# Input prefetch guard, skip-term schedule, weight set-up placement and batch-norm wait handling in a software-pipelined gated-convolution plus ternary-FFN kernel

A Trainium2 kernel in raw Bass, reviewed for correctness before it was run.

## The reference

~~~python
import numpy as np
import jax
import jax.numpy as jnp
def _softmax(x, axis=-1):
    return jax.nn.softmax(x, axis=axis)
def _gelu(x):
    return jax.nn.gelu(x, approximate=True)
def _silu(x):
    return jax.nn.silu(x)
def _sigmoid(x):
    return jax.nn.sigmoid(x)
def _layernorm(x, axis=-1, eps=1e-05):
    m = jnp.mean(x, axis=axis, keepdims=True)
    v = jnp.var(x, axis=axis, keepdims=True)
    return (x - m) / jnp.sqrt(v + eps)
def _scatter_add(tgt, idx, src, axis=0):
    return tgt.at[idx].add(src)
def _segment_sum(src, seg, n):
    return jax.ops.segment_sum(src, seg, n)
kernel_name = 'mk_xattn_ffn_d1_seqx_r8_071066'
def setup_inputs(seed: int=0):
    np.random.seed(seed)
    _w = jnp.asarray
    def _rec_inputs():
        import jax
        import jax.numpy as jnp
        _rk = jax.random.key(seed)
        x = -0.0002928 + 1 * jax.random.normal(jax.random.fold_in(_rk, 1), (16, 128, 256), jnp.float32)
        _lenS = 128 - jax.random.randint(jax.random.fold_in(_rk, 7), (16,), 0, max(1, 128 // 4) + 1, jnp.int32)
        _lenS2 = 128 - jax.random.randint(jax.random.fold_in(_rk, 8), (16,), 0, max(1, 128 // 4) + 1, jnp.int32)
        fside_S2_0 = -0.00337071 + 1.01897 * jax.random.normal(jax.random.fold_in(_rk, 11), (128,), jnp.float32)
        _ctx_2048P = jax.random.normal(jax.random.fold_in(_rk, 12), (16, 16, 256), jnp.float32)
        _ctx_2048c = jax.random.dirichlet(jax.random.fold_in(_rk, 512), 0.3 * jnp.ones((16,), jnp.float32), (16, 128))
        _ctx_2048t = jnp.einsum('bsk,bkd->bsd', _ctx_2048c, _ctx_2048P)
        _ctx_2048t = _ctx_2048t * jax.lax.rsqrt(jnp.mean(jnp.square(_ctx_2048t)) + 1e-12) * 0.953939
        ctx_2048 = 0.000675642 + 1.00031 * (_ctx_2048t + 0.3 * jax.random.normal(jax.random.fold_in(_rk, 612), (16, 128, 256), jnp.float32))
        return (x, fside_S2_0, ctx_2048)
    x, fside_S2_0, ctx_2048 = _rec_inputs()
    def _L0_xattn_setup():
        import jax, jax.numpy as jnp
        import numpy as np
        key = jax.random.key(seed)
        ks = jax.random.split(key, 5)
        B, D, L, NH = (2, 128, 256, 8)
        H = D // NH
        return {'v': jax.random.normal(ks[0], (B, D, L), jnp.float32), 'k': jax.random.normal(ks[1], (H, L), jnp.float32) * 0.1, 'bias': jax.random.normal(ks[2], (D,), jnp.float32), 'x1': jax.random.normal(ks[3], (B, D, L), jnp.float32), 'x2': jax.random.normal(ks[4], (B, D, L), jnp.float32), 'num_heads': NH}
    _L0_xattn_all = _L0_xattn_setup()
    _L0_xattn_in = {k: v for k, v in _L0_xattn_all.items() if k in ('k',)}
    del _L0_xattn_all
    def _L0_ffn_setup():
        import jax, jax.numpy as jnp
        import numpy as np
        D_MODEL = 256
        HIDDEN = 4 * D_MODEL
        B, S = (2, 512)
        def bit_linear(x, w, b):
            gamma_x = jnp.clip(jnp.max(jnp.abs(x), axis=-1, keepdims=True), 1e-05, None)
            scale_x = 127.0 / gamma_x
            x_dq = jnp.clip(jnp.round(x * scale_x), -128.0, 127.0) / scale_x
            x_ste = x + jax.lax.stop_gradient(x_dq - x)
            gamma_w = jnp.clip(jnp.mean(jnp.abs(w)), 1e-05, None)
            w_dq = jnp.clip(jnp.round(w / gamma_w), -1.0, 1.0) * gamma_w
            w_ste = w + jax.lax.stop_gradient(w_dq - w)
            return jnp.einsum('bsd,hd->bsh', x_ste, w_ste) + b
        key = jax.random.key(seed)
        ks = jax.random.split(key, 7)
        std = 0.02
        return {'x': jax.random.normal(ks[0], (B, S, D_MODEL), dtype=jnp.float32), 'gate_w': jax.random.normal(ks[1], (HIDDEN, D_MODEL), dtype=jnp.float32) * std, 'gate_b': jnp.zeros((HIDDEN,), dtype=jnp.float32), 'val_w': jax.random.normal(ks[2], (HIDDEN, D_MODEL), dtype=jnp.float32) * std, 'val_b': jnp.zeros((HIDDEN,), dtype=jnp.float32), 'out_w': jax.random.normal(ks[3], (D_MODEL, HIDDEN), dtype=jnp.float32) * std, 'out_b': jnp.zeros((D_MODEL,), dtype=jnp.float32)}
    _L0_ffn_all = _L0_ffn_setup()
    _L0_ffn_in = {k: v for k, v in _L0_ffn_all.items() if k in ('gate_w', 'gate_b', 'val_w', 'val_b', 'out_w', 'out_b')}
    del _L0_ffn_all
    return {'x': x, 'fside_S2_0': fside_S2_0, 'ctx_2048': ctx_2048, 'L0_xattn_k': _L0_xattn_in['k'], 'L0_ffn_gate_w': _L0_ffn_in['gate_w'], 'L0_ffn_gate_b': _L0_ffn_in['gate_b'], 'L0_ffn_val_w': _L0_ffn_in['val_w'], 'L0_ffn_val_b': _L0_ffn_in['val_b'], 'L0_ffn_out_w': _L0_ffn_in['out_w'], 'L0_ffn_out_b': _L0_ffn_in['out_b']}
def reference(x, fside_S2_0, ctx_2048, L0_xattn_k, L0_ffn_gate_w, L0_ffn_gate_b, L0_ffn_val_w, L0_ffn_val_b, L0_ffn_out_w, L0_ffn_out_b):
    import jax
    import jax.numpy as jnp
    def _L0_xattn_ref(v, k, bias, x1, x2, num_heads):
        import jax, jax.numpy as jnp
        import numpy as np
        B, D, L = v.shape
        H = D // num_heads
        fft_size = 2 * L
        vr = v.reshape(B, H, num_heads, L)
        x1r = x1.reshape(B, H, num_heads, L)
        x2r = x2.reshape(B, H, num_heads, L)
        kv = vr[:, :, :, None, :] * x2r[:, :, None, :, :]
        k_f = jnp.fft.rfft(k.astype(jnp.float32), n=fft_size)
        y = jnp.fft.irfft(jnp.fft.rfft(kv, n=fft_size) * k_f[None, :, None, None, :], n=fft_size)[..., :L]
        skip = bias.astype(jnp.float32).reshape(H, num_heads)[None, :, :, None, None]
        y = y + kv * skip
        out = jnp.einsum('bhijl,bhil->bhjl', y, x1r)
        return out.reshape(B, D, L)
    def _L0_ffn_ref(x, gate_w, gate_b, val_w, val_b, out_w, out_b):
        import jax, jax.numpy as jnp
        import numpy as np
        D_MODEL = 256
        HIDDEN = 4 * D_MODEL
        B, S = (2, 512)
        def bit_linear(x, w, b):
            gamma_x = jnp.clip(jnp.max(jnp.abs(x), axis=-1, keepdims=True), 1e-05, None)
            scale_x = 127.0 / gamma_x
            x_dq = jnp.clip(jnp.round(x * scale_x), -128.0, 127.0) / scale_x
            x_ste = x + jax.lax.stop_gradient(x_dq - x)
            gamma_w = jnp.clip(jnp.mean(jnp.abs(w)), 1e-05, None)
            w_dq = jnp.clip(jnp.round(w / gamma_w), -1.0, 1.0) * gamma_w
            w_ste = w + jax.lax.stop_gradient(w_dq - w)
            return jnp.einsum('bsd,hd->bsh', x_ste, w_ste) + b
        gate = jax.nn.silu(bit_linear(x, gate_w, gate_b))
        val = bit_linear(x, val_w, val_b)
        return bit_linear(gate * val, out_w, out_b)
    x = x + _L0_xattn_ref(_layernorm(x, axis=-1), L0_xattn_k, fside_S2_0, ctx_2048, ctx_2048, 8)
    x = x + _L0_ffn_ref(_layernorm(x, axis=-1), L0_ffn_gate_w, L0_ffn_gate_b, L0_ffn_val_w, L0_ffn_val_b, L0_ffn_out_w, L0_ffn_out_b)
    return x
_drawn_inputs = setup_inputs
def setup_inputs(seed=0):
    import zlib
    import numpy as np
    out = dict(_drawn_inputs(seed))
    spreads = {'L0_ffn_gate_b': (0.0, 0.8), 'L0_ffn_val_b': (0.0, 0.8), 'L0_ffn_out_b': (0.0, 0.422)}
    factors = {'L0_ffn_gate_w': 8.0, 'L0_ffn_val_w': 8.0, 'L0_ffn_out_w': 8.0}
    for name, (base, spread) in spreads.items():
        noise = np.random.default_rng([zlib.crc32(name.encode()), seed]).standard_normal(out[name].shape)
        drawn = base * np.exp(spread * noise) if base else spread * noise
        out[name] = jnp.asarray(drawn.astype(out[name].dtype))
    for name, factor in factors.items():
        out[name] = (out[name] * factor).astype(out[name].dtype)
    return out
~~~

## The kernel before

This version failed with a data race:

~~~text
RaceCondition: Single-core race (core 0)
WRITE(x_all) without proper synchronization with prior op WRITE(x_all) that updates inputs_in to 64, but this WRITE only waited on inputs_in >= 48. Both are SDMA packets (numbered per (queue, engine) ring, over the whole run, in the order their producers registered them): prior is packets on HWDGE queue of SP (qSPDynamicHW) engines 0,1,2,3,4,5,6,7,8,9,10,11,12,13,14,15 (#5 on engine 0); current is packets on HWDGE queue of SP (qSPDynamicHW) engines 0,1,2,3,4,5,6,7,8,9,10,11,12,13,14,15 (#8 on engine 0): same ring (engine 0), but no packet from #5 up to (not including) #8 carries DMB or WB, and [cut]
Prior Instruction I-58 :  SP DMACopy wait:S[inputs_in]>=48 out=[dt.float32@x_all_set+512:[[4096, 128], [1, 512]]] in=[dt.float32@in_x_set+512:[[4096, 128], [1, 512]]] queue=qSPDynamicHW mode=Copy oob_is_err=True cce_op=AluOpType.bypass single_packet=False ant_dge_precooked=True  update:S[inputs_in]+=16
Current Instruction I-62 :  SP DMACopy wait:S[inputs_in]>=48 out=[dt.float32@x_all_set+512:[[4096, 128], [1, 512]]] in=[dt.float32@in_x_set+512:[[4096, 128], [1, 512]]] queue=qSPDynamicHW mode=Copy oob_is_err=True cce_op=AluOpType.bypass single_packet=False ant_dge_precooked=True  update:S[inputs_in]+=16
~~~

~~~python
from contextlib import ExitStack
import concourse.bass as bass
from concourse import mybir
B, D, L = 16, 128, 256
NH = 8
TILES = D // NH
P = 128
HALVES = L // P
PAIRS = B * NH * NH
UNIT = 512
HIDDEN = 4 * L
HCH = HIDDEN // P
LN_EPS = 1e-5
CLIP = 1e-5
QMAX = 127.0
ROUND = float(3 << 22)
OFFSET = 0x3F80
ROUND_BITS = ROUND + OFFSET
FIRST = -3
LAST = TILES + 3
LOOP = (4, TILES - 4)
def build(nc, x_d, c_d, ct_d, toep_d, skip_d, gw_d, vw_d, ow_d, gb_d, vb_d, ob_d,
          ident_d, blocks_d, out_d):
    f32, bf16, i16 = mybir.dt.float32, mybir.dt.bfloat16, mybir.dt.int16
    ALU, ACT, AX = mybir.AluOpType, mybir.ActivationFunctionType, mybir.AxisListType
    ctx = ExitStack()
    with ctx:
        def sb(name, shape, dt=f32):
            return ctx.enter_context(nc.sbuf_tensor(name, shape, dt))
        def sem(name):
            return ctx.enter_context(nc.semaphore(name))
        x_all = sb("x_all", [P, TILES * L])
        c_all = sb("c_all", [P, TILES * L])
        ct_all = sb("ct_all", [P, TILES * L])
        skip_all = sb("skip_all", [P, TILES])
        toep = sb("toep", [P, 2, L])
        v = sb("v", [P, 2, L])
        vT = sb("vT", [P, 2, L])
        kv = sb("kv", [P, 2, HALVES * PAIRS])
        vc = sb("vc", [P, 2, L])
        skipsum = sb("skipsum", [P, 2, P])
        xn = sb("xn", [P, 2, L])
        xq = sb("xq", [P, 2, L])
        xqT = sb("xqT", [P, 2, L], bf16)
        aT = sb("aT", [P, 2, P], bf16)
        scales = sb("scales", [P, 2, 2])
        out_scale = sb("out_scale", [P, 2, 1])
        res = sb("res", [P, 2, L])
        prod = sb("prod", [P, HALVES * PAIRS])
        sum4 = sb("sum4", [P, HALVES * PAIRS // 2])
        sum2 = sb("sum2", [P, HALVES * PAIRS // 4])
        sum1 = sb("sum1", [P, L])
        term = sb("term", [P, 2, L])
        silu_g = sb("silu_g", [P, HIDDEN])
        hid = sb("hid", [P, HIDDEN])
        hq = sb("hq", [P, HIDDEN])
        hqT = sb("hqT", [P, HIDDEN], bf16)
        a_parts = sb("a_parts", [P, P], bf16)
        st1 = sb("st1", [P, 6])
        mv1 = sb("mv1", [P, 2, 2])
        ve1 = sb("ve1", [P, 2, 1])
        rstd1 = sb("rstd1", [P, 2, 1])
        st2 = sb("st2", [P, 6])
        mv2 = sb("mv2", [P, 2])
        ve2 = sb("ve2", [P, 1])
        rstd2 = sb("rstd2", [P, 1])
        xmax = sb("xmax", [P, 1])
        step_x = sb("step_x", [P, 1])
        inv_x = sb("inv_x", [P, 2, 1])
        rest = sb("rest", [P, 2])
        hmax = sb("hmax", [P, 1])
        range_h = sb("range_h", [P, 1])
        inv_h = sb("inv_h", [P, 1])
        quant_h = sb("quant_h", [P, 1])
        ident = sb("ident", [P, P])
        ident16 = sb("ident16", [P, P], bf16)
        ones = sb("ones", [P, P])
        blocks = sb("blocks", [P, P])
        minus_half = sb("minus_half", [P, 1])
        w_raw = sb("w_raw", [P, 3, 2 * HIDDEN])
        w_clip = sb("w_clip", [P, 2 * HIDDEN])
        w_round = sb("w_round", [P, 2 * HIDDEN])
        w_abs = sb("w_abs", [P, 2 * HIDDEN], bf16)
        w_t = sb("w_t", [P, 3, 2 * HIDDEN], bf16)
        w_sums = sb("w_sums", [P, 3])
        gam = sb("gam", [P, 3])
        inv_gam = sb("inv_gam", [P, 3])
        gam_out = sb("gam_out", [P, 1])
        bias_in = sb("bias_in", [P, 2 * HIDDEN])
        bias = sb("bias", [P, 2 * HIDDEN])
        bias_hi = sb("bias_hi", [P, 2 * HIDDEN], bf16)
        bias_rest = sb("bias_rest", [P, 2 * HIDDEN])
        bias_rows = sb("bias_rows", [P, 2 * HIDDEN], bf16)
        ob = sb("ob", [P, L])
        def bank(name):
            return ctx.enter_context(nc.psum_tensor(name, [P, UNIT], f32))
        y_bank = [bank("y_a"), bank("y_b"), bank("y_c")]
        Y_OF = (0, 1, 2, 0)
        g_bank, v_bank = bank("g_bank"), bank("v_bank")
        z_bank = bank("z_bank")
        mix_bank = bank("mix_bank")
        o_bank = bank("o_bank")
        z16 = z_bank[:, :].bitcast(bf16)
        zi16 = z_bank[:, :].bitcast(i16)
        o16 = o_bank[:, :].bitcast(bf16)
        oi16 = o_bank[:, :].bitcast(i16)
        xq16 = xq[:, :, :].rearrange("p u l -> p (u l)").bitcast(bf16)
        hq16 = hq[:, :].bitcast(bf16)
        consts_in = sem("consts_in")
        w_in = [sem(f"w_in{n}") for n in range(3)]
        bias_in_sem = sem("bias_in_sem")
        inputs_in = sem("inputs_in")
        toep_in = [sem("toep_in0"), sem("toep_in1")]
        stored = [sem("stored0"), sem("stored1")]
        setup_ready = sem("setup_ready")
        ident16_ready = sem("ident16_ready")
        wabs_done = sem("wabs_done")
        gam_in_psum = sem("gam_in_psum")
        setup_chain = sem("setup_chain")
        wround_done = sem("wround_done")
        wt_done = sem("wt_done")
        bias_ready = sem("bias_ready")
        ln1_chain = sem("ln1_chain")
        var1_ready = sem("var1_ready")
        rstd1_ready = sem("rstd1_ready")
        v_ready = sem("v_ready")
        vT_in_psum = sem("vT_in_psum")
        vT_ready = sem("vT_ready")
        kv_ready = sem("kv_ready")
        skip_ready = sem("skip_ready")
        y_ready = sem("y_ready")
        prod_done = sem("prod_done")
        sum4_done = sem("sum4_done")
        sum2_done = sem("sum2_done")
        sum1_ready = sem("sum1_ready")
        mix_in_psum = sem("mix_in_psum")
        mix_chain = sem("mix_chain")
        x2_ready = sem("x2_ready")
        ln2_chain = sem("ln2_chain")
        var2_ready = sem("var2_ready")
        rstd2_ready = sem("rstd2_ready")
        xn_ready = sem("xn_ready")
        xmax_ready = sem("xmax_ready")
        step_ready = sem("step_ready")
        inv_ready = sem("inv_ready")
        scales_ready = sem("scales_ready")
        split_chain = sem("split_chain")
        parts_ready = sem("parts_ready")
        xb_ready = sem("xb_ready")
        xq_ready = sem("xq_ready")
        xqT_in_psum = sem("xqT_in_psum")
        xqT_ready = sem("xqT_ready")
        gv_in_psum = sem("gv_in_psum")
        silu_done = sem("silu_done")
        hid_done = sem("hid_done")
        hscale_chain = sem("hscale_chain")
        quant_ready = sem("quant_ready")
        oscale_ready = sem("oscale_ready")
        hq_ready = sem("hq_ready")
        hqT_in_psum = sem("hqT_in_psum")
        hqT_ready = sem("hqT_ready")
        out_in_psum = sem("out_in_psum")
        res_ready = sem("res_ready")
        def wait(eng, s, n):
            if not isinstance(n, int) or n > 0:
                eng.wait_ge(s, n)
        def pipeline(eng, step):
            def peeled(ts):
                for t in ts:
                    step(t, t % 2, t // 2, lambda tile: 0 <= tile < TILES)
            peeled(range(FIRST, LOOP[0]))
            with eng.Fori(LOOP[0] // 2, LOOP[1] // 2) as g:
                for u in range(2):
                    step(2 * g + u, u, g, lambda tile: True)
            peeled(range(LOOP[1], LAST))
        def row(all_, t):
            return all_[:, bass.ts(t, L)]
        block = ctx.enter_context(nc.Block())
        @block.sync
        def _(sp):
            def load_pair(g):
                cols = bass.ts(g, 2 * L)
                if not isinstance(g, int) or g > 0:
                    sp.wait_ge(inputs_in, 48 * g)
                sp.dma_start(x_all[:, cols], x_d[:, cols]).then_inc(inputs_in, 16)
                sp.dma_start(ct_all[:, cols], ct_d[:, cols]).then_inc(inputs_in, 16)
                sp.dma_start(c_all[:, cols], c_d[:, cols]).then_inc(inputs_in, 16)
            def load_toep(t, u):
                sp.dma_start(toep[:, u, :], row(toep_d, t)).then_inc(toep_in[u], 16)
            load_pair(0)
            load_toep(0, 0)
            load_toep(1, 1)
            load_pair(1)
            def step(t, u, g, active):
                if active(t - 3):
                    sp.wait_ge(res_ready, t - 3 + 1)
                    sp.dma_start(row(out_d, t - 3), res[:, 1 - u, :]).then_inc(stored[1 - u], 16)
                if u == 0 and active(t + 4):
                    load_pair(g + 2)
                if active(t) and active(t + 2):
                    sp.wait_ge(y_ready, 4 * (t + 1))
                    load_toep(t + 2, u)
            pipeline(sp, step)
            for u in range(2):
                sp.wait_ge(stored[u], 16 * (TILES // 2))
        @block.gpsimd
        def _(pool):
            pool.memset(ones[:, :], 1.0)
            pool.memset(minus_half[:, :], -0.5)
            pool.memset(a_parts[:, :], 0.0)
            pool.memset(bias_in[:, :], 0.0)
            pool.memset(bias_rows[:, :], 0.0).then_inc(setup_ready, 1)
            pool.wait_ge(setup_ready, 1)
            for q in range(3):
                for n, b_d in enumerate((gb_d, vb_d)):
                    pool.dma_start(bias_in[32 * q:32 * q + 3, n * HIDDEN:(n + 1) * HIDDEN],
                                   b_d.partition_broadcast(3)).then_inc(bias_in_sem, 16)
            pool.wait_ge(consts_in, 16 * 4)
            def rstd(var, out, ready, done, n):
                wait(pool, ready, n)
                pool.tensor_tensor(out, var, minus_half[:, :], ALU.pow).then_inc(done, 1)
            def kv_half(t, u, half):
                pool.wait_ge(vT_ready, t + 1)
                wait(pool, y_ready, 4 * (t - 1))
                cols = ct_all[:, bass.ds(t * L + half * P, P)]
                o = kv[:, u, half * PAIRS:(half + 1) * PAIRS]
                pool.tensor_tensor(
                    o.rearrange("p (b i j) -> p b i j", i=NH, j=NH),
                    vT[:, u, half * P:(half + 1) * P].rearrange("p (b i) -> p b i", i=NH)
                    .unsqueeze(3).broadcast_to([P, B, NH, NH]),
                    cols.rearrange("p (b j) -> p b j", j=NH)
                    .unsqueeze(2).broadcast_to([P, B, NH, NH]),
                    ALU.mult).then_inc(kv_ready, 1)
            def add_half(t, half):
                pool.wait_ge(prod_done, 4 * t + 2 * (half + 1))
                wait(pool, sum2_done, t)
                src = prod[:, half * PAIRS:(half + 1) * PAIRS].rearrange("p (b s) -> p b s", b=B)
                o = sum4[:, half * PAIRS // 2:(half + 1) * PAIRS // 2]
                pool.tensor_tensor(o.rearrange("p (b s) -> p b s", b=B), src[:, :, 0:32],
                                   src[:, :, 32:64], ALU.add).then_inc(sum4_done, 1)
            def step(t, u, g, active):
                if active(t):
                    add_half(t, 0)
                if active(t + 2):
                    kv_half(t + 2, u, 0)
                if active(t - 1):
                    rstd(ve2[:, :], rstd2[:, :], var2_ready, rstd2_ready, t)
                if active(t + 2):
                    kv_half(t + 2, u, 1)
                    wait(pool, mix_in_psum, t + 1)
                    pool.tensor_tensor(vc[:, u, :], v[:, u, :], row(c_all, t + 2), ALU.mult)
                    pool.tensor_tensor(skipsum[:, u, :], blocks[:, :],
                                       skip_all[:, bass.ds(t + 2, 1)].broadcast_to([P, P]),
                                       ALU.mult).then_inc(skip_ready, 1)
                if active(t + 3):
                    rstd(ve1[:, 1 - u, :], rstd1[:, 1 - u, :], var1_ready, rstd1_ready, t + 4)
                if active(t - 1):
                    pool.wait_ge(xn_ready, t)
                    pool.tensor_tensor(row(x_all, t - 1), row(x_all, t - 1), ob[:, :],
                                       ALU.add).then_inc(xb_ready, 1)
                if active(t):
                    add_half(t, 1)
            pipeline(pool, step)
        @block.scalar
        def _(act):
            act.dma_start(ident[:, :], ident_d).then_inc(consts_in, 16)
            act.dma_start(blocks[:, :], blocks_d).then_inc(consts_in, 16)
            act.dma_start(skip_all[:, :], skip_d).then_inc(consts_in, 16)
            act.dma_start(ob[:, :], ob_d.partition_broadcast(P)).then_inc(consts_in, 16)
            for n, w_d in enumerate((gw_d, vw_d, ow_d)):
                act.dma_start(w_raw[:, n, :], w_d).then_inc(w_in[n], 16)
            act.wait_ge(consts_in, 16 * 4)
            act.activation(ident16[:, :], ident[:, :], ACT.Copy).then_inc(ident16_ready, 1)
            for n in range(3):
                act.wait_ge(w_in[n], 16)
                if n > 0:
                    act.wait_ge(wabs_done, n)
                act.activation(w_abs[:, :], w_raw[:, n, :], ACT.Abs,
                               accum_out=w_sums[:, n:n + 1]).then_inc(wabs_done, 1)
            def ternary(n):
                act.wait_ge(wround_done, n + 1)
                act.activation(w_t[:, n, :], w_round[:, :], ACT.Copy, bias=-ROUND)\
                   .then_inc(wt_done, 1)
            def silu(t, u, half):
                act.wait_ge(gv_in_psum, 2 * t + half + 1)
                act.wait_ge(scales_ready, t + 1)
                wait(act, hid_done, 2 * (t - 1) + half + 1)
                act.activation(silu_g[:, half * UNIT:(half + 1) * UNIT], g_bank[:, :], ACT.Silu,
                               scale=scales[:, u, 0:1]).then_inc(silu_done, 1)
            def step(t, u, g, active):
                if active(t - 2):
                    silu(t - 2, u, 0)
                if active(t - 3):
                    act.wait_ge(hqT_in_psum, t - 2)
                    wait(act, out_in_psum, t - 3)
                    act.activation(hqT[:, :], oi16[:, :], ACT.Copy, bias=-float(OFFSET))\
                       .then_inc(hqT_ready, 1)
                if active(t + 2):
                    act.wait_ge(vT_in_psum, t + 3)
                    wait(act, kv_ready, 2 * (t + 1))
                    act.activation(vT[:, u, :], z_bank[:, 0:L], ACT.Copy).then_inc(vT_ready, 1)
                if active(t - 2):
                    silu(t - 2, u, 1)
                if active(t - 1):
                    act.wait_ge(xn_ready, t)
                    act.wait_ge(inv_ready, t)
                    wait(act, xqT_in_psum, t - 2)
                    act.activation(xq[:, 1 - u, :], xn[:, 1 - u, :], ACT.Copy, bias=ROUND_BITS,
                                   scale=inv_x[:, 1 - u, :]).then_inc(xq_ready, 1)
                if active(t - 2):
                    act.wait_ge(quant_ready, t - 1)
                    wait(act, hqT_in_psum, t - 2)
                    act.activation(hq[:, :], hid[:, :], ACT.Copy, bias=ROUND_BITS,
                                   scale=quant_h[:, :]).then_inc(hq_ready, 1)
                if active(t - 1):
                    act.wait_ge(xqT_in_psum, t)
                    wait(act, gv_in_psum, 2 * (t - 2))
                    act.activation(xqT[:, 1 - u, :], zi16[:, 2 * L:3 * L], ACT.Copy,
                                   bias=-float(OFFSET))
                    act.activation(aT[:, 1 - u, :], z16[:, 3 * L:3 * L + P], ACT.Copy)\
                       .then_inc(xqT_ready, 1)
                if isinstance(t, int) and t in (-3, -2, -1):
                    ternary(t + 3)
            pipeline(act, step)
        @block.vector
        def _(dve):
            def stats1(t, u, g):
                dve.wait_ge(inputs_in, 48 * (g + 1))
                dve.wait_ge(setup_ready, 1)
                dve.bn_stats(st1[:, :], row(x_all, t)).then_inc(ln1_chain, 1)
                dve.wait_ge(ln1_chain, 2 * t + 1)
                wait(dve, v_ready, t - 1)
                dve.wait_ge(setup_ready, 1)
                dve.bn_aggr(mv1[:, u, :], st1[:, :]).then_inc(ln1_chain, 1)
                dve.wait_ge(ln1_chain, 2 * t + 2)
                dve.tensor_scalar(ve1[:, u, :], mv1[:, u, 1:2], LN_EPS, None, ALU.add)\
                   .then_inc(var1_ready, 1)
            def norm1(t, u):
                dve.wait_ge(rstd1_ready, t + 1)
                wait(dve, vT_in_psum, t - 1)
                wait(dve, skip_ready, t - 1)
                dve.tensor_scalar(v[:, u, :], row(x_all, t), mv1[:, u, 0:1], rstd1[:, u, :],
                                  ALU.subtract, ALU.mult).then_inc(v_ready, 1)
            def product(t, unit):
                half, part = unit // 2, unit % 2
                dve.wait_ge(y_ready, 4 * t + unit + 1)
                wait(dve, sum4_done, 2 * (t - 1) + half + 1)
                c = ct_all[:, bass.ds(t * L + half * P + part * P // 2, P // 2)]
                o = prod[:, unit * UNIT:(unit + 1) * UNIT]
                dve.tensor_tensor(
                    o.rearrange("p (s j) -> p s j", j=NH),
                    y_bank[Y_OF[unit]][:, :].rearrange("p (s j) -> p s j", j=NH),
                    c.unsqueeze(2).broadcast_to([P, P // 2, NH]),
                    ALU.mult).then_inc(prod_done, 1)
            def fold(t):
                dve.wait_ge(sum4_done, 2 * t + 2)
                s4 = sum4[:, :].rearrange("p (b s) -> p b s", s=32)
                s2 = sum2[:, :].rearrange("p (b s) -> p b s", s=16)
                dve.tensor_tensor(s2, s4[:, :, 0:16], s4[:, :, 16:32], ALU.add)\
                   .then_inc(sum2_done, 1)
                dve.wait_ge(sum2_done, t + 1)
                wait(dve, mix_in_psum, t)
                dve.tensor_tensor(sum1[:, :].rearrange("p (b s) -> p b s", s=8),
                                  s2[:, :, 0:8], s2[:, :, 8:16], ALU.add).then_inc(sum1_ready, 1)
            def mixed(t, u):
                dve.wait_ge(mix_in_psum, t + 1)
                dve.tensor_tensor(term[:, 0, :], mix_bank[:, L:2 * L], row(c_all, t), ALU.mult)\
                   .then_inc(mix_chain, 1)
                dve.wait_ge(mix_chain, 2 * t + 1)
                dve.tensor_tensor(term[:, 1, :], term[:, 0, :], row(x_all, t), ALU.add)\
                   .then_inc(mix_chain, 1)
                dve.wait_ge(mix_chain, 2 * t + 2)
                dve.tensor_tensor(row(x_all, t), mix_bank[:, 0:L], term[:, 1, :], ALU.add)\
                   .then_inc(x2_ready, 1)
                dve.wait_ge(x2_ready, t + 1)
                dve.wait_ge(setup_ready, 1)
                dve.bn_stats(st2[:, :], row(x_all, t)).then_inc(ln2_chain, 1)
                dve.wait_ge(ln2_chain, 2 * t + 1)
                dve.wait_ge(setup_ready, 1)
                dve.bn_aggr(mv2[:, :], st2[:, :]).then_inc(ln2_chain, 1)
                dve.wait_ge(ln2_chain, 2 * t + 2)
                dve.tensor_scalar(ve2[:, :], mv2[:, 1:2], LN_EPS, None, ALU.add)\
                   .then_inc(var2_ready, 1)
            def quant_x(t, u):
                dve.wait_ge(rstd2_ready, t + 1)
                wait(dve, xq_ready, t - 1)
                dve.tensor_scalar(xn[:, u, :], row(x_all, t), mv2[:, 0:1], rstd2[:, :],
                                  ALU.subtract, ALU.mult).then_inc(xn_ready, 1)
                dve.wait_ge(xn_ready, t + 1)
                dve.tensor_reduce(xmax[:, :], xn[:, u, :], AX.X, ALU.max,
                                  apply_absolute_value=True).then_inc(xmax_ready, 1)
                dve.wait_ge(xmax_ready, t + 1)
                dve.tensor_scalar(step_x[:, :], xmax[:, :], CLIP, 1.0 / QMAX, ALU.max, ALU.mult)\
                   .then_inc(step_ready, 1)
                dve.wait_ge(step_ready, t + 1)
                dve.reciprocal(inv_x[:, u, :], step_x[:, :]).then_inc(inv_ready, 1)
                wait(dve, oscale_ready, t - 1)
                dve.tensor_scalar(scales[:, u, :], gam[:, 0:2], step_x[:, :], None, ALU.mult)\
                   .then_inc(scales_ready, 1)
                dve.wait_ge(inv_ready, t + 1)
                wait(dve, xqT_in_psum, t)
                cols = a_parts[:, :].rearrange("p (q s) -> p q s", s=32)
                dve.tensor_copy(cols[:, 0:3, 0], inv_x[:, u, :].broadcast_to([P, 3]))\
                   .then_inc(split_chain, 1)
                dve.wait_ge(split_chain, 4 * t + 1)
                dve.tensor_tensor(rest[:, 0:1], inv_x[:, u, :], a_parts[:, 0:1], ALU.subtract)\
                   .then_inc(split_chain, 1)
                dve.wait_ge(split_chain, 4 * t + 2)
                dve.tensor_copy(cols[:, 0:3, 1], rest[:, 0:1].broadcast_to([P, 3]))\
                   .then_inc(split_chain, 1)
                dve.wait_ge(split_chain, 4 * t + 3)
                dve.tensor_tensor(rest[:, 1:2], rest[:, 0:1], a_parts[:, 1:2], ALU.subtract)\
                   .then_inc(split_chain, 1)
                dve.wait_ge(split_chain, 4 * t + 4)
                dve.tensor_copy(cols[:, 0:3, 2], rest[:, 1:2].broadcast_to([P, 3]))\
                   .then_inc(parts_ready, 1)
            def hidden(t, half):
                dve.wait_ge(silu_done, 2 * t + half + 1)
                wait(dve, hq_ready, t)
                cols = slice(half * UNIT, (half + 1) * UNIT)
                dve.tensor_tensor(hid[:, cols], v_bank[:, :], silu_g[:, cols], ALU.mult)\
                   .then_inc(hid_done, 1)
            def quant_hidden(t, u):
                dve.wait_ge(hid_done, 2 * t + 2)
                dve.tensor_reduce(hmax[:, :], hid[:, :], AX.X, ALU.max,
                                  apply_absolute_value=True).then_inc(hscale_chain, 1)
                dve.wait_ge(hscale_chain, 3 * t + 1)
                dve.tensor_scalar(range_h[:, :], hmax[:, :], scales[:, u, 1:2], CLIP,
                                  ALU.mult, ALU.max).then_inc(hscale_chain, 1)
                dve.wait_ge(hscale_chain, 3 * t + 2)
                dve.reciprocal(inv_h[:, :], range_h[:, :]).then_inc(hscale_chain, 1)
                dve.wait_ge(hscale_chain, 3 * t + 3)
                dve.tensor_scalar(quant_h[:, :], inv_h[:, :], scales[:, u, 1:2], QMAX,
                                  ALU.mult, ALU.mult).then_inc(quant_ready, 1)
                wait(dve, res_ready, t - 1)
                dve.tensor_scalar(out_scale[:, u, :], range_h[:, :], gam_out[:, :], None,
                                  ALU.mult).then_inc(oscale_ready, 1)
            def result(t, u, g):
                dve.wait_ge(out_in_psum, t + 1)
                dve.wait_ge(oscale_ready, t + 1)
                dve.wait_ge(xb_ready, t + 1)
                wait(dve, stored[u], 16 * g)
                dve.scalar_tensor_tensor(res[:, u, :], o_bank[:, 0:L], out_scale[:, u, :],
                                         row(x_all, t), ALU.mult, ALU.add).then_inc(res_ready, 1)
            def set_up():
                count = [0]
                def then(ins):
                    count[0] += 1
                    ins.then_inc(setup_chain, 1)
                    dve.wait_ge(setup_chain, count[0])
                dve.wait_ge(gam_in_psum, 1)
                then(dve.tensor_scalar(gam[:, :], o_bank[:, 0:3], 1.0 / (L * HIDDEN), CLIP,
                                       ALU.mult, ALU.max))
                then(dve.reciprocal(inv_gam[:, :], gam[:, :]))
                then(dve.tensor_scalar(gam_out[:, :], gam[:, 2:3], 1.0 / QMAX, None, ALU.mult))
                for n in range(3):
                    wait(dve, wt_done, n)
                    then(dve.tensor_scalar(w_clip[:, :], w_raw[:, n, :], inv_gam[:, n:n + 1], 1.0,
                                           ALU.mult, ALU.min))
                    dve.tensor_scalar(w_round[:, :], w_clip[:, :], -1.0, ROUND, ALU.max, ALU.add)\
                       .then_inc(wround_done, 1)
                    dve.wait_ge(wround_done, n + 1)
                dve.wait_ge(bias_in_sem, 16 * 6)
                dve.wait_ge(setup_ready, 1)
                for n in range(2):
                    cols = slice(n * HIDDEN, (n + 1) * HIDDEN)
                    then(dve.tensor_scalar(bias[:, cols], bias_in[:, cols], inv_gam[:, n:n + 1],
                                           None, ALU.mult))
                then(dve.tensor_copy(bias_hi[:, :], bias[:, :]))
                then(dve.tensor_copy(bias_rows[0:32, :], bias_hi[0:32, :]))
                then(dve.tensor_tensor(bias_rest[:, :], bias[:, :], bias_hi[:, :], ALU.subtract))
                then(dve.tensor_copy(bias_hi[:, :], bias_rest[:, :]))
                then(dve.tensor_copy(bias_rows[32:64, :], bias_hi[32:64, :]))
                then(dve.tensor_tensor(bias[:, :], bias_rest[:, :], bias_hi[:, :], ALU.subtract))
                dve.tensor_copy(bias_rows[64:96, :], bias[64:96, :]).then_inc(bias_ready, 1)
            def step(t, u, g, active):
                if active(t):
                    product(t, 0)
                if active(t - 2):
                    hidden(t - 2, 0)
                if active(t):
                    product(t, 1)
                if active(t + 3):
                    stats1(t + 3, 1 - u, g + 1 + u)
                if active(t - 1):
                    mixed(t - 1, 1 - u)
                if active(t):
                    product(t, 2)
                if active(t - 1):
                    quant_x(t - 1, 1 - u)
                if active(t - 2):
                    hidden(t - 2, 1)
                    quant_hidden(t - 2, u)
                if active(t - 3):
                    result(t - 3, 1 - u, g - 2 + u)
                if active(t):
                    product(t, 3)
                    fold(t)
                if active(t + 3):
                    norm1(t + 3, 1 - u)
                if isinstance(t, int) and t == -2:
                    set_up()
            pipeline(dve, step)
        @block.tensor
        def _(pe):
            pe.wait_ge(consts_in, 16 * 4)
            pe.wait_ge(ident16_ready, 1)
            pe.wait_ge(setup_ready, 1)
            def conv(t, u, g, unit):
                half, part = unit // 2, unit % 2
                if unit == 0:
                    pe.wait_ge(toep_in[u], 16 * (g + 1))
                if part == 0:
                    pe.wait_ge(kv_ready, 2 * t + 1 + half)
                wait(pe, prod_done, 4 * t + (1 if unit == 3 else 0))
                bank_ = y_bank[Y_OF[unit]]
                k = kv[:, u, :].rearrange("p (m s) -> p m s", m=HALVES)
                cols = slice(part * UNIT, (part + 1) * UNIT)
                if half == 1:
                    pe.matmul(bank_[:, :], toep[:, u, P:2 * P], k[:, 0, cols],
                              start=True, stop=False)
                pe.matmul(bank_[:, :], toep[:, u, 0:P], k[:, half, cols],
                          start=(half == 0), stop=True).then_inc(y_ready, 1)
            def transpose_v(t, u):
                pe.wait_ge(v_ready, t + 1)
                wait(pe, xqT_ready, t - 3)
                wait(pe, vT_ready, t)
                for half in range(HALVES):
                    mm = pe.transpose(z_bank[:, half * P:(half + 1) * P],
                                      v[:, u, half * P:(half + 1) * P], ident[:, :])
                mm.then_inc(vT_in_psum, 1)
            def mix(t, u):
                pe.wait_ge(sum1_ready, t + 1)
                pe.wait_ge(skip_ready, t + 1)
                wait(pe, x2_ready, t)
                for half in range(HALVES):
                    pe.transpose(mix_bank[:, half * P:(half + 1) * P],
                                 sum1[:, half * P:(half + 1) * P], ident[:, :])
                pe.matmul(mix_bank[:, L:2 * L], skipsum[:, u, :], vc[:, u, :],
                          start=True, stop=True).then_inc(mix_in_psum, 1)
            def transpose_xq(t, u, vt_count):
                pe.wait_ge(xq_ready, t + 1)
                pe.wait_ge(parts_ready, t + 1)
                wait(pe, vT_ready, vt_count)
                wait(pe, xqT_ready, t)
                for half in range(HALVES):
                    first = 2 * (u * L + half * P)
                    pe.transpose(z16[:, 2 * L + half * P:2 * L + (half + 1) * P],
                                 xq16[:, first:first + 2 * P:2], ident16[:, :])
                pe.transpose(z16[:, 3 * L:3 * L + P], a_parts[:, :], ident16[:, :])\
                  .then_inc(xqT_in_psum, 1)
            def gate_val(t, u, half):
                pe.wait_ge(xqT_ready, t + 1)
                wait(pe, silu_done, 2 * t + half)
                wait(pe, hid_done, 2 * t + half)
                for n, bank_ in enumerate((g_bank, v_bank)):
                    for c in range(HALVES):
                        first = c * HIDDEN + half * UNIT
                        pe.matmul(bank_[:, :], xqT[:, u, c * P:(c + 1) * P],
                                  w_t[:, n, first:first + UNIT], start=(c == 0), stop=False)
                    first = n * HIDDEN + half * UNIT
                    mm = pe.matmul(bank_[:, :], aT[:, u, :], bias_rows[:, first:first + UNIT],
                                   start=False, stop=True)
                mm.then_inc(gv_in_psum, 1)
            def transpose_hq(t):
                pe.wait_ge(hq_ready, t + 1)
                wait(pe, res_ready, t)
                for c in range(HCH):
                    mm = pe.transpose(o16[:, c * P:(c + 1) * P],
                                      hq16[:, 2 * c * P:2 * (c + 1) * P:2], ident16[:, :])
                mm.then_inc(hqT_in_psum, 1)
            def project(t):
                pe.wait_ge(hqT_ready, t + 1)
                for c in range(HCH):
                    mm = pe.matmul(o_bank[:, 0:L], hqT[:, c * P:(c + 1) * P],
                                   w_t[:, 2, c * L:(c + 1) * L],
                                   start=(c == 0), stop=(c == HCH - 1))
                mm.then_inc(out_in_psum, 1)
            def step(t, u, g, active):
                if active(t):
                    conv(t, u, g, 0)
                if active(t - 2):
                    if isinstance(t, int) and t == 2:
                        pe.wait_ge(wt_done, 3)
                        pe.wait_ge(bias_ready, 1)
                    gate_val(t - 2, u, 0)
                if active(t):
                    conv(t, u, g, 1)
                if active(t - 3):
                    transpose_hq(t - 3)
                if active(t + 2):
                    transpose_v(t + 2, u)
                if active(t - 1):
                    mix(t - 1, 1 - u)
                if active(t):
                    conv(t, u, g, 2)
                if active(t - 2):
                    gate_val(t - 2, u, 1)
                if active(t - 3):
                    project(t - 3)
                if active(t):
                    conv(t, u, g, 3)
                if active(t - 1):
                    transpose_xq(t - 1, 1 - u, t + 3 if active(t + 2) else TILES)
                if isinstance(t, int) and t == -2:
                    pe.wait_ge(wabs_done, 3)
                    pe.matmul(o_bank[:, 0:3], ones[:, :], w_sums[:, :], start=True, stop=True)\
                      .then_inc(gam_in_psum, 1)
            pipeline(pe, step)
def kernel(x, fside_S2_0, ctx_2048, L0_xattn_k, L0_ffn_gate_w, L0_ffn_gate_b, L0_ffn_val_w,
           L0_ffn_val_b, L0_ffn_out_w, L0_ffn_out_b):
    import numpy as np
    import concourse.bacc as bacc
    from concourse.bass_utils import run_bass_kernel_spmd
    def rows(a):
        a = np.asarray(a).reshape(B, TILES, NH, L)
        return np.ascontiguousarray(a.transpose(0, 2, 1, 3).reshape(P, TILES * L))
    def columns(a):
        a = np.asarray(a).reshape(B, TILES, NH, HALVES, P)
        return np.ascontiguousarray(a.transpose(4, 1, 3, 0, 2).reshape(P, TILES * L))
    def weights(w):
        w = np.asarray(w)
        n = w.shape[0]
        return np.ascontiguousarray(w.reshape(n, -1, P).transpose(2, 1, 0).reshape(P, -1))
    def toeplitz(k):
        k = np.asarray(k)
        padded = np.concatenate([np.zeros((TILES, P), k.dtype), k], axis=1)
        shifted = np.lib.stride_tricks.sliding_window_view(padded, L, axis=1)[:, P:0:-1]
        return np.ascontiguousarray(shifted.transpose(1, 0, 2).reshape(P, TILES * L))
    skip = np.asarray(fside_S2_0).reshape(TILES, NH)
    arrays = {
        "x": rows(x), "c": rows(ctx_2048), "ct": columns(ctx_2048),
        "toep": toeplitz(L0_xattn_k),
        "skip": np.ascontiguousarray(np.tile(skip.T, (B, 1))),
        "gw": weights(L0_ffn_gate_w), "vw": weights(L0_ffn_val_w), "ow": weights(L0_ffn_out_w),
        "gb": np.asarray(L0_ffn_gate_b), "vb": np.asarray(L0_ffn_val_b),
        "ob": np.asarray(L0_ffn_out_b),
        "ident": np.eye(P, dtype=np.float32),
        "blocks": np.kron(np.eye(B, dtype=np.float32), np.ones((NH, NH), np.float32)),
    }
    nc = bacc.Bacc("TRN2", target_bir_lowering=False, num_devices=1)
    arrays = {f"in_{n}": a for n, a in arrays.items()}
    args = [nc.dram_tensor(n, a.shape, mybir.dt.from_np(a.dtype), kind="ExternalInput").ap()
            for n, a in arrays.items()]
    out = nc.dram_tensor("out", (P, TILES * L), mybir.dt.float32, kind="ExternalOutput").ap()
    build(nc, *args, out)
    r = run_bass_kernel_spmd(nc, [arrays], core_ids=[0])
    got = r.results[0]["out"].reshape(B, NH, TILES, L)
    return np.ascontiguousarray(got.transpose(0, 2, 1, 3).reshape(B, D, L))
~~~

## The change

The kernel runs 16 tiles through a hand-synchronised five-engine pipeline: layernorm, Toeplitz convolution of pairwise products, mixing, a second layernorm, then a quantised gated FFN. This revision loads each pair of input tiles exactly once by letting the steady prefetch start only at tile 0. It computes the skip-term operands one step later, for tile t+1, and splits weight and bias preparation over steps -1 and 0, so that no engine waits on work queued behind itself. A one-word memset on the vector engine now takes the waits in front of each `bn_stats` and `bn_aggr`.

~~~diff
--- before.py
+++ after.py
@@ -55,8 +55,9 @@
         hid = sb("hid", [P, HIDDEN])
         hq = sb("hq", [P, HIDDEN])
         hqT = sb("hqT", [P, HIDDEN], bf16)
         a_parts = sb("a_parts", [P, P], bf16)
+        gate_word = sb("gate_word", [1, 1])
         st1 = sb("st1", [P, 6])
         mv1 = sb("mv1", [P, 2, 2])
         ve1 = sb("ve1", [P, 2, 1])
         rstd1 = sb("rstd1", [P, 2, 1])
@@ -194,9 +195,9 @@
             def step(t, u, g, active):
                 if active(t - 3):
                     sp.wait_ge(res_ready, t - 3 + 1)
                     sp.dma_start(row(out_d, t - 3), res[:, 1 - u, :]).then_inc(stored[1 - u], 16)
-                if u == 0 and active(t + 4):
+                if u == 0 and active(t) and active(t + 4):
                     load_pair(g + 2)
                 if active(t) and active(t + 2):
                     sp.wait_ge(y_ready, 4 * (t + 1))
                     load_toep(t + 2, u)
@@ -246,12 +247,15 @@
                 if active(t - 1):
                     rstd(ve2[:, :], rstd2[:, :], var2_ready, rstd2_ready, t)
                 if active(t + 2):
                     kv_half(t + 2, u, 1)
-                    wait(pool, mix_in_psum, t + 1)
-                    pool.tensor_tensor(vc[:, u, :], v[:, u, :], row(c_all, t + 2), ALU.mult)
-                    pool.tensor_tensor(skipsum[:, u, :], blocks[:, :],
-                                       skip_all[:, bass.ds(t + 2, 1)].broadcast_to([P, P]),
+                if active(t + 1):
+                    wait(pool, mix_in_psum, t)
+                    pool.wait_ge(v_ready, t + 2)
+                    pool.tensor_tensor(vc[:, 1 - u, :], v[:, 1 - u, :], row(c_all, t + 1),
+                                       ALU.mult)
+                    pool.tensor_tensor(skipsum[:, 1 - u, :], blocks[:, :],
+                                       skip_all[:, bass.ds(t + 1, 1)].broadcast_to([P, P]),
                                        ALU.mult).then_inc(skip_ready, 1)
                 if active(t + 3):
                     rstd(ve1[:, 1 - u, :], rstd1[:, 1 - u, :], var1_ready, rstd1_ready, t + 4)
                 if active(t - 1):
@@ -318,20 +322,25 @@
                     act.activation(xqT[:, 1 - u, :], zi16[:, 2 * L:3 * L], ACT.Copy,
                                    bias=-float(OFFSET))
                     act.activation(aT[:, 1 - u, :], z16[:, 3 * L:3 * L + P], ACT.Copy)\
                        .then_inc(xqT_ready, 1)
-                if isinstance(t, int) and t in (-3, -2, -1):
-                    ternary(t + 3)
+                if isinstance(t, int) and t == -1:
+                    ternary(0)
+                if isinstance(t, int) and t == 0:
+                    ternary(1)
+                    ternary(2)
             pipeline(act, step)
         @block.vector
         def _(dve):
+            def carry_waits():
+                dve.memset(gate_word[:, :], 0.0)
             def stats1(t, u, g):
                 dve.wait_ge(inputs_in, 48 * (g + 1))
-                dve.wait_ge(setup_ready, 1)
+                carry_waits()
                 dve.bn_stats(st1[:, :], row(x_all, t)).then_inc(ln1_chain, 1)
                 dve.wait_ge(ln1_chain, 2 * t + 1)
                 wait(dve, v_ready, t - 1)
-                dve.wait_ge(setup_ready, 1)
+                carry_waits()
                 dve.bn_aggr(mv1[:, u, :], st1[:, :]).then_inc(ln1_chain, 1)
                 dve.wait_ge(ln1_chain, 2 * t + 2)
                 dve.tensor_scalar(ve1[:, u, :], mv1[:, u, 1:2], LN_EPS, None, ALU.add)\
                    .then_inc(var1_ready, 1)
@@ -372,12 +381,12 @@
                 dve.wait_ge(mix_chain, 2 * t + 2)
                 dve.tensor_tensor(row(x_all, t), mix_bank[:, 0:L], term[:, 1, :], ALU.add)\
                    .then_inc(x2_ready, 1)
                 dve.wait_ge(x2_ready, t + 1)
-                dve.wait_ge(setup_ready, 1)
+                carry_waits()
                 dve.bn_stats(st2[:, :], row(x_all, t)).then_inc(ln2_chain, 1)
                 dve.wait_ge(ln2_chain, 2 * t + 1)
-                dve.wait_ge(setup_ready, 1)
+                carry_waits()
                 dve.bn_aggr(mv2[:, :], st2[:, :]).then_inc(ln2_chain, 1)
                 dve.wait_ge(ln2_chain, 2 * t + 2)
                 dve.tensor_scalar(ve2[:, :], mv2[:, 1:2], LN_EPS, None, ALU.add)\
                    .then_inc(var2_ready, 1)
@@ -441,26 +450,28 @@
                 dve.wait_ge(xb_ready, t + 1)
                 wait(dve, stored[u], 16 * g)
                 dve.scalar_tensor_tensor(res[:, u, :], o_bank[:, 0:L], out_scale[:, u, :],
                                          row(x_all, t), ALU.mult, ALU.add).then_inc(res_ready, 1)
-            def set_up():
-                count = [0]
-                def then(ins):
-                    count[0] += 1
-                    ins.then_inc(setup_chain, 1)
-                    dve.wait_ge(setup_chain, count[0])
+            count = [0]
+            def then(ins):
+                count[0] += 1
+                ins.then_inc(setup_chain, 1)
+                dve.wait_ge(setup_chain, count[0])
+            def weight_scales():
                 dve.wait_ge(gam_in_psum, 1)
                 then(dve.tensor_scalar(gam[:, :], o_bank[:, 0:3], 1.0 / (L * HIDDEN), CLIP,
                                        ALU.mult, ALU.max))
                 then(dve.reciprocal(inv_gam[:, :], gam[:, :]))
                 then(dve.tensor_scalar(gam_out[:, :], gam[:, 2:3], 1.0 / QMAX, None, ALU.mult))
-                for n in range(3):
+            def ternary_weights(ns):
+                for n in ns:
                     wait(dve, wt_done, n)
                     then(dve.tensor_scalar(w_clip[:, :], w_raw[:, n, :], inv_gam[:, n:n + 1], 1.0,
                                            ALU.mult, ALU.min))
                     dve.tensor_scalar(w_round[:, :], w_clip[:, :], -1.0, ROUND, ALU.max, ALU.add)\
                        .then_inc(wround_done, 1)
                     dve.wait_ge(wround_done, n + 1)
+            def split_bias():
                 dve.wait_ge(bias_in_sem, 16 * 6)
                 dve.wait_ge(setup_ready, 1)
                 for n in range(2):
                     cols = slice(n * HIDDEN, (n + 1) * HIDDEN)
@@ -497,10 +508,14 @@
                     product(t, 3)
                     fold(t)
                 if active(t + 3):
                     norm1(t + 3, 1 - u)
-                if isinstance(t, int) and t == -2:
-                    set_up()
+                if isinstance(t, int) and t == -1:
+                    weight_scales()
+                    ternary_weights([0])
+                if isinstance(t, int) and t == 0:
+                    ternary_weights([1, 2])
+                    split_bias()
             pipeline(dve, step)
         @block.tensor
         def _(pe):
             pe.wait_ge(consts_in, 16 * 4)
~~~

## The check

The check is the build for the chip, then a run in the instruction-level simulator with its race detector on. The run must end, and the outputs must be finite and agree with the reference within bounds. The ways it can end:

A. it passes
B. a data race: two accesses to the same memory (SBUF, PSUM or DRAM) that nothing orders, a PSUM bank conflict among them
C. a semaphore race: a wait that different increments can meet, or an increment or clear that is not ordered with a wait and can change what the wait sees
D. deadlock or hang: instructions wait on each other for ever, whether the build finds the cycle, the simulator stops, or the run times out
E. NaN or inf turns up in an output or on the way
F. wrong values: finite, but they differ from the reference by more than the check allows
G. a read of memory that was never written or still holds another tile's data, or an access out of bounds
H. the build refuses the kernel: no space, an operand or instruction that the hardware rules do not allow, or a check of the builder such as low-precision accumulation
I. the chip stops the program with an error

## The review, before the run

**Input loads.** `if u == 0 and active(t) and active(t + 4)` drops the t=-2 call that repeated `load_pair(1)`. Pairs 0 and 1 are explicit, t=0 and t=2 load pairs 2 and 3, the loop (g=2..5) loads 4..7, and t=12 loads none. Each pair is written once. Pair g waits for `inputs_in >= 48*g`, so only three increments are open at a time and every wait is a full total. `stats1(t+3)` waits on pair g+1+u, the right pair for both parities. Pool never waits on `inputs_in`, but its reads of `ct_all` and `c_all` follow `vT_ready` or `v_ready`, which follow the DVE wait.

**Skip operands.** Pool step t writes slot `1 - u` for tile t+1 after `mix_in_psum >= t`. That means mix(t-1), the previous reader of the slot, is done. `v_ready >= t+2` covers v of tile t+1. `skip_ready` reaches t+2 at step t. `norm1(t+3)` asks for exactly t+2 before overwriting that v slot, and mix(t-1) asks for t. Safe. Tile 15 is produced at t=14.

**Deadlock, steady step.**
- - conv(t,0..3) needs only the Toeplitz load, older kv, older products and product(t,0).
- gate_val(t-2,1) needs silu half 0 and hidden half 0, both early in step t.
- project(t-3) needs hqT, whose transposes come earlier in PE order.
- - So `y_ready` reaches 4t+4 and Pool passes `kv_half(t+2, 0)`, then rstd2, `kv_half(t+2, 1)`, skip and rstd1.
- quant_x follows rstd2; xb, xq and transpose_xq follow quant_x; the last add follows product(t,3), and fold and norm1 follow the last add. No edge points backwards.

**Deadlock, prologue.** At t=-1, norm1(2) needs `skip_ready` 1, which Pool step -1 gives. `weight_scales` needs `gam_in_psum`, issued by PE at t=-2. `ternary(0)` sits after vT(1) on ACT. At t=0 the DVE needs `wt_done` 2, which `ternary(1)` gives after vT(2); that depends on v_ready 3 from step -1. PE asks for `wt_done` 3 and `bias_ready` only at t=2. No cycle.

**Epilogue.** `vt_count` becomes 16, mix(15) finds `skip_ready` 16, and the final `stored` waits are 128 each. All are reached.

**PSUM.** z_bank is shared by transpose_v and transpose_xq: the first waits for `xqT_ready` t-1, the second for `vT_ready` t+3. y banks wait on `prod_done` 4t, or 4t+1 for the reused bank 0. g and v banks wait on `silu_done` and `hid_done`; o_bank on `hqT_ready`, then `res_ready`; mix_bank on `x2_ready`. These serialise each bank, which the Trainium skill's PSUM page requires between engines. Accumulation groups do not overlap inside a bank.

**Same-engine hazards.** The Trainium skill's VectorE page says the pipeline drain does not make a read-after-write safe. The statistics, scale, split and set-up chains all wait on their own semaphores.

**Least trusted place.** `dve.memset(gate_word[:, :], 0.0)` carries no increment and is repeated four times per step. Each pair of memsets has a `bn_stats` or `bn_aggr` between them whose increment is waited on before the next memset, so in-order completion orders them. The xqT/aT and vc/skipsum pairs rely on the same rule. `bn_stats` follows the memset in one queue, so it inherits the wait. Removing the `setup_ready` waits is harmless: `split_bias` still waits on it before a_parts is first touched by DVE, and the rstd path orders it too.

**Space.** About 203 KiB per partition; the new word adds almost nothing against roughly 208 KiB.

**Numerics.** The low half of ROUND+0x3F80+q is a normal bf16, exact through the transpose. Bias parts (3×3) reproduce bias·inv_x/gam. The Toeplitz indexing k[c-p], the layouts and the folds over i match the reference. Rounding ties may flip rarely, with small effect.

**Uninitialised reads.** a_parts, bias_in and bias_rows are zeroed first; every PSUM range read has been written.

Chances: A 72, B 11, C 2, D 4, E 2, F 4, G 1, H 3, I 1.

Forecast: A

## The result

The version passed the check.

## Why

**Input loads.** The earlier run decides this place. There I-58 and I-62 both wrote `x_all_set+512` after the same wait, `S[inputs_in]>=48`. Column 512 is pair 1.

In the old code the first came from the explicit `load_pair(1)`. The second came from step t=-2, where u=0, g=-1 and `load_pair(g + 2)` is `load_pair(1)` again, because `active(t + 4)` is `active(2)`. With `if u == 0 and active(t) and active(t + 4)` the calls are t=0 and t=2 for pairs 2 and 3, then the loop for pairs 4 to 7. Each pair is written once, so `inputs_in` ends pair g at exactly 48·(g+1), the value `stats1` waits for. The duplicate would also have let later `stats1` waits pass one pair early (not run).

**Skip operands.** Pool at step t now writes tile t+1 after `wait(pool, mix_in_psum, t)`. That count means `mix(t-1)`, the last reader of slot `1 - u`, has finished. `pool.wait_ge(v_ready, t + 2)` covers v of tile t+1. `norm1(t+3)` reuses that v slot and waits for `skip_ready` t+2, which Pool gives in the same step.

The old line waited for `mix_in_psum` t+1. At t=0 that is `mix(0)`, which needs `fold(0)`. `fold(0)` needs `sum4_done` 2, and `add_half(0, 1)` stands later in the same Pool step. Read from the code, that is a deadlock (not run, since the race stopped the old version first).

A lag of one more step would also fail. `norm1(t+3)` in DVE step t would need Pool step t+1, which begins by waiting on products of DVE step t+1 (not run).

**Weight set-up.** In the old order ACT stood at `ternary(0)` at the end of step -3, with `vT(0)` behind it in step -2. DVE stood at `norm1(1)` in step -2, with `set_up` behind it. `norm1(1)` waits for `rstd1_ready` 2. Pool gives that only after `kv_half(0, 0)`, which waits for `vT_ready` 1 from ACT. That is a cycle by reading (not run).

Now `ternary(0)` follows `vT(1)` on ACT at t=-1, and `weight_scales` follows `norm1(2)` on DVE at t=-1. At t=0, `ternary(1)` follows `vT(2)`, which needs `v_ready` 3 from DVE step -1. In these chains no waited-for event depends on work queued behind the waiter. Moving `ternary(1)` back to t=-1 on ACT, with `ternary_weights([1, 2])` left at t=0 on DVE, would close a similar loop through `norm1(3)`, `kv_half(2, 0)` and `vT(2)` (not run).

**The gate memset.** `carry_waits()` puts `dve.memset(gate_word[:, :], 0.0)` between the waits and `bn_stats` or `bn_aggr`. Nothing reads `gate_word`. Between any two such memsets lies an instruction whose increment DVE waits for. The increment is not the memset's own, so the order of the repeated writes also rests on DVE finishing its instructions in queue order.

**PSUM and numerics.** Bank reuse is counted: y banks by `prod_done`, `z_bank` by `xqT_ready` and `vT_ready`, `o_bank` by `hqT_ready` and `res_ready`. `ROUND_BITS` leaves 0x3F80+q in the low half-word. For |q| ≤ 128 that is a normal bf16 pattern, which the transpose moves unchanged, and ACT subtracts `OFFSET` from the int16 view.

**Not settled.** No run shows whether the old `setup_ready` waits in front of `bn_stats` were insufficient, so the need for the memset is open. Nor does any run show each of the three repairs alone.

## On a chip

The Trainium skill's page on activation LUTs says results carry a per-function error budget, so `Silu` may move a value across a rounding tie in `hq`. The code also signals `vc` only through the increment on the following `skipsum` instruction. The skill's TensorE page describes each GpSimd core's queue as strict FIFO, which supports that, but no chip run is shown.

## The review in hindsight

The forecast was right. The deciding step was to walk the steady step and the prologue engine by engine, in code order, with real counts: `y_ready` 4t+4, `skip_ready` t+2, and `wt_done` 2 at t=0 through `vT(2)` and `v_ready` 3. That closed the deadlock question, the main danger of moving the skip operands and the weight set-up.

The input-load count was equally concrete: it listed which step loads which pair and matched `stats1` to the pair totals. The memset was named as the least trusted place and then closed by the increments waited on between repeats.

One thing could have been sharper. The review checked the new order without counting out the old one, where the wait for `mix_in_psum` t+1 and the early `ternary(0)` both form cycles. Doing so would have shown why the pieces moved and how little slack the new places have.

## What to carry to other kernels

When a software pipeline has both explicit preloads and a guarded prefetch, list every call with its step and index, negative steps included; a duplicate shows up as a second write and as a shifted semaphore total. When work moves between steps, write each engine's code order for the first steps and check that no chain of waits leads back to work queued behind the instruction that starts it. A run that stops at a race says nothing about the waits it never reached, so the rest must still be counted.
